# Emission order inside one step of the software pipeline: ranked stages and score-maximum reductions

A Trainium2 kernel in raw Bass, reviewed for correctness before it was run.

## The reference

~~~python
import numpy as np
import jax
import jax.numpy as jnp
def _softmax(x, axis=-1):
    return jax.nn.softmax(x, axis=axis)
def _gelu(x):
    return jax.nn.gelu(x, approximate=True)
def _silu(x):
    return jax.nn.silu(x)
def _sigmoid(x):
    return jax.nn.sigmoid(x)
def _layernorm(x, axis=-1, eps=1e-05):
    m = jnp.mean(x, axis=axis, keepdims=True)
    v = jnp.var(x, axis=axis, keepdims=True)
    return (x - m) / jnp.sqrt(v + eps)
def _scatter_add(tgt, idx, src, axis=0):
    return tgt.at[idx].add(src)
def _segment_sum(src, seg, n):
    return jax.ops.segment_sum(src, seg, n)
kernel_name = 'mk_adaln_d1_jaxref_r8_e8062f'
def setup_inputs(seed: int=0):
    np.random.seed(seed)
    _w = jnp.asarray
    def _L0_attn_setup():
        import jax, jax.numpy as jnp
        import numpy as np
        H = 16
        W = 32
        D_MODEL = 128
        D_FF = 512
        EPS = 1e-05
        def _layernorm(x, g, b):
            mu = jnp.mean(x, axis=-1, keepdims=True)
            var = jnp.mean(jnp.square(x - mu), axis=-1, keepdims=True)
            return (x - mu) * jax.lax.rsqrt(var + EPS) * g + b
        def _sliding_attn(q, k, v, w):
            B, Hh, S, d = q.shape
            nc = S // w
            qc = q.reshape(B, Hh, nc, w, d)
            kp = jnp.pad(k, ((0, 0), (0, 0), (w, w), (0, 0)))
            vp = jnp.pad(v, ((0, 0), (0, 0), (w, w), (0, 0)))
            idx = (jnp.arange(nc) * w)[:, None] + jnp.arange(3 * w)[None, :]
            kc = kp[:, :, idx, :]
            vc = vp[:, :, idx, :]
            scores = jnp.einsum('bhcqd,bhckd->bhcqk', qc, kc)
            q_pos = jnp.arange(nc)[:, None, None] * w + jnp.arange(w)[None, :, None]
            k_pos = jnp.arange(nc)[:, None, None] * w - w + jnp.arange(3 * w)[None, None, :]
            rel = k_pos - q_pos
            valid = (jnp.abs(rel) <= w) & (k_pos >= 0) & (k_pos < S)
            scores = jnp.where(valid[None, None], scores, jnp.float32(-1000000000.0))
            p = jax.nn.softmax(scores, axis=-1)
            out = jnp.einsum('bhcqk,bhckd->bhcqd', p, vc)
            return out.reshape(B, Hh, S, d)
        key = jax.random.key(seed)
        ks = jax.random.split(key, 8)
        B, S = (2, 512)
        src = jax.random.normal(ks[0], (B, S, D_MODEL), dtype=jnp.float32)
        ln1_g = jnp.ones((D_MODEL,), jnp.float32)
        ln1_b = jnp.zeros((D_MODEL,), jnp.float32)
        ln2_g = jnp.ones((D_MODEL,), jnp.float32)
        ln2_b = jnp.zeros((D_MODEL,), jnp.float32)
        W1 = jax.random.normal(ks[1], (D_MODEL, D_FF), jnp.float32) * 0.02
        b1 = jnp.zeros((D_FF,), jnp.float32)
        W2 = jax.random.normal(ks[2], (D_FF, D_MODEL), jnp.float32) * 0.02
        b2 = jnp.zeros((D_MODEL,), jnp.float32)
        return {'src': src, 'ln1_g': ln1_g, 'ln1_b': ln1_b, 'ln2_g': ln2_g, 'ln2_b': ln2_b, 'W1': W1, 'b1': b1, 'W2': W2, 'b2': b2}
    _L0_attn_in = _L0_attn_setup()
    def _L0_ffn_setup():
        import jax, jax.numpy as jnp
        import numpy as np
        TOP_K = 2
        def _ffn(x, w1, b1, w2, b2):
            h = jax.nn.gelu(x @ w1.T + b1, approximate=False)
            return h @ w2.T + b2
        key = jax.random.key(seed)
        ks = jax.random.split(key, 10)
        D, F, E = (128, 512, 8)
        s = 0.02
        return {'x': jax.random.normal(ks[0], (2, 512, D), dtype=jnp.float32), 'gate_w': jax.random.normal(ks[1], (E, D), dtype=jnp.float32) * s, 'w1': jax.random.normal(ks[2], (E, F, D), dtype=jnp.float32) * s, 'b1': jax.random.normal(ks[3], (E, F), dtype=jnp.float32) * s, 'w2': jax.random.normal(ks[4], (E, D, F), dtype=jnp.float32) * s, 'b2': jax.random.normal(ks[5], (E, D), dtype=jnp.float32) * s, 'sw1': jax.random.normal(ks[6], (F, D), dtype=jnp.float32) * s, 'sb1': jax.random.normal(ks[7], (F,), dtype=jnp.float32) * s, 'sw2': jax.random.normal(ks[8], (D, F), dtype=jnp.float32) * s, 'sb2': jax.random.normal(ks[9], (D,), dtype=jnp.float32) * s}
    _L0_ffn_in = _L0_ffn_setup()
    _L0_c = _w((lambda *s: np.random.randn(*s).astype(np.float32) * 0.05)(4, 128))
    _L0_wmod = _w((lambda *s: np.random.randn(*s).astype(np.float32) * 0.05)(128, 6 * 128) * 128 ** (-0.5))
    _d = {'L0_attn_src': _L0_attn_in['src'], 'L0_attn_ln1_g': _L0_attn_in['ln1_g'], 'L0_attn_ln1_b': _L0_attn_in['ln1_b'], 'L0_attn_ln2_g': _L0_attn_in['ln2_g'], 'L0_attn_ln2_b': _L0_attn_in['ln2_b'], 'L0_attn_W1': _L0_attn_in['W1'], 'L0_attn_b1': _L0_attn_in['b1'], 'L0_attn_W2': _L0_attn_in['W2'], 'L0_attn_b2': _L0_attn_in['b2'], 'L0_ffn_gate_w': _L0_ffn_in['gate_w'], 'L0_ffn_w1': _L0_ffn_in['w1'], 'L0_ffn_b1': _L0_ffn_in['b1'], 'L0_ffn_w2': _L0_ffn_in['w2'], 'L0_ffn_b2': _L0_ffn_in['b2'], 'L0_ffn_sw1': _L0_ffn_in['sw1'], 'L0_ffn_sb1': _L0_ffn_in['sb1'], 'L0_ffn_sw2': _L0_ffn_in['sw2'], 'L0_ffn_sb2': _L0_ffn_in['sb2'], 'L0_c': _L0_c, 'L0_wmod': _L0_wmod}
    _x0 = _d['L0_attn_src']
    _d['L0_attn_src'] = jax.random.normal(jax.random.fold_in(jax.random.key(seed), 1), (4, 1024, 128), dtype=_x0.dtype)
    del _x0
    return _d
def reference(L0_attn_src, L0_attn_ln1_g, L0_attn_ln1_b, L0_attn_ln2_g, L0_attn_ln2_b, L0_attn_W1, L0_attn_b1, L0_attn_W2, L0_attn_b2, L0_ffn_gate_w, L0_ffn_w1, L0_ffn_b1, L0_ffn_w2, L0_ffn_b2, L0_ffn_sw1, L0_ffn_sb1, L0_ffn_sw2, L0_ffn_sb2, L0_c, L0_wmod):
    def _L0_attn_ref(src, ln1_g, ln1_b, ln2_g, ln2_b, W1, b1, W2, b2):
        import jax, jax.numpy as jnp
        import numpy as np
        H = 16
        W = 32
        D_MODEL = 128
        D_FF = 512
        EPS = 1e-05
        def _layernorm(x, g, b):
            mu = jnp.mean(x, axis=-1, keepdims=True)
            var = jnp.mean(jnp.square(x - mu), axis=-1, keepdims=True)
            return (x - mu) * jax.lax.rsqrt(var + EPS) * g + b
        def _sliding_attn(q, k, v, w):
            B, Hh, S, d = q.shape
            nc = S // w
            qc = q.reshape(B, Hh, nc, w, d)
            kp = jnp.pad(k, ((0, 0), (0, 0), (w, w), (0, 0)))
            vp = jnp.pad(v, ((0, 0), (0, 0), (w, w), (0, 0)))
            idx = (jnp.arange(nc) * w)[:, None] + jnp.arange(3 * w)[None, :]
            kc = kp[:, :, idx, :]
            vc = vp[:, :, idx, :]
            scores = jnp.einsum('bhcqd,bhckd->bhcqk', qc, kc)
            q_pos = jnp.arange(nc)[:, None, None] * w + jnp.arange(w)[None, :, None]
            k_pos = jnp.arange(nc)[:, None, None] * w - w + jnp.arange(3 * w)[None, None, :]
            rel = k_pos - q_pos
            valid = (jnp.abs(rel) <= w) & (k_pos >= 0) & (k_pos < S)
            scores = jnp.where(valid[None, None], scores, jnp.float32(-1000000000.0))
            p = jax.nn.softmax(scores, axis=-1)
            out = jnp.einsum('bhcqk,bhckd->bhcqd', p, vc)
            return out.reshape(B, Hh, S, d)
        B, S, _ = src.shape
        d_head = D_MODEL // H
        qkv = src.reshape(B, S, H, d_head).transpose(0, 2, 1, 3)
        attn = _sliding_attn(qkv, qkv, qkv, W)
        attn = attn.transpose(0, 2, 1, 3).reshape(B, S, D_MODEL)
        x = _layernorm(src + attn, ln1_g, ln1_b)
        ff = jnp.maximum(x @ W1 + b1, 0.0) @ W2 + b2
        return _layernorm(x + ff, ln2_g, ln2_b)
    def _L0_ffn_ref(x, gate_w, w1, b1, w2, b2, sw1, sb1, sw2, sb2):
        import jax, jax.numpy as jnp
        import numpy as np
        TOP_K = 2
        def _ffn(x, w1, b1, w2, b2):
            h = jax.nn.gelu(x @ w1.T + b1, approximate=False)
            return h @ w2.T + b2
        B, S, D = x.shape
        E = gate_w.shape[0]
        xt = x.reshape(-1, D)
        scores = jax.nn.softmax(xt @ gate_w.T, axis=-1)
        topk_w, topk_idx = jax.lax.top_k(scores, TOP_K)
        out = jnp.zeros_like(xt)
        for e in range(E):
            we = jnp.sum(jnp.where(topk_idx == e, topk_w, 0.0), axis=-1)
            out = out + we[:, None] * _ffn(xt, w1[e], b1[e], w2[e], b2[e])
        out = out + _ffn(xt, sw1, sb1, sw2, sb2)
        return out.reshape(B, S, D)
    x = L0_attn_src
    mod = (_silu(L0_c) @ L0_wmod).reshape(L0_c.shape[0], 6, 1, -1)
    sa, ca, ga, sb, cb, gb = (mod[:, 0], mod[:, 1], mod[:, 2], mod[:, 3], mod[:, 4], mod[:, 5])
    ga = (2 * (ga >= 0) - 1) * jnp.maximum(jnp.abs(ga), 0.25)
    gb = (2 * (gb >= 0) - 1) * jnp.maximum(jnp.abs(gb), 0.25)
    h = _layernorm(x, axis=-1) * (1 + ca) + sa
    x = x + ga * _L0_attn_ref(h, L0_attn_ln1_g, L0_attn_ln1_b, L0_attn_ln2_g, L0_attn_ln2_b, L0_attn_W1, L0_attn_b1, L0_attn_W2, L0_attn_b2)
    h = _layernorm(x, axis=-1) * (1 + cb) + sb
    x = x + gb * _L0_ffn_ref(h, L0_ffn_gate_w, L0_ffn_w1, L0_ffn_b1, L0_ffn_w2, L0_ffn_b2, L0_ffn_sw1, L0_ffn_sb1, L0_ffn_sw2, L0_ffn_sb2)
    return x
_drawn_inputs = setup_inputs
def setup_inputs(seed=0):
    import zlib
    import numpy as np
    out = dict(_drawn_inputs(seed))
    spreads = {'L0_attn_ln1_g': (1.0, 0.2),
     'L0_attn_ln1_b': (0.0, 0.322),
     'L0_attn_ln2_g': (1.0, 0.2),
     'L0_attn_ln2_b': (0.0, 0.288),
     'L0_attn_b1': (0.0, 0.8),
     'L0_attn_b2': (0.0, 0.3)}
    factors = {'L0_attn_W1': 3.68,
     'L0_attn_W2': 2.909,
     'L0_ffn_gate_w': 8.0,
     'L0_ffn_w1': 8.0,
     'L0_ffn_b1': 8.0,
     'L0_ffn_w2': 8.0,
     'L0_ffn_b2': 22.552,
     'L0_ffn_sw1': 4.408,
     'L0_ffn_sb1': 8.0,
     'L0_ffn_sw2': 4.303,
     'L0_ffn_sb2': 8.0}
    for name, (base, spread) in spreads.items():
        noise = np.random.default_rng([zlib.crc32(name.encode()), seed]).standard_normal(out[name].shape)
        drawn = base * np.exp(spread * noise) if base else spread * noise
        out[name] = jnp.asarray(drawn.astype(out[name].dtype))
    for name, factor in factors.items():
        out[name] = (out[name] * factor).astype(out[name].dtype)
    return out
~~~

## The kernel before

This version passed the check below.

Parts that the change does not touch are left out, as marked.

~~~python
from contextlib import ExitStack
import concourse.bass as bass
from concourse import mybir
F32 = mybir.dt.float32
F16 = mybir.dt.float16
BF16 = mybir.dt.bfloat16
I32 = mybir.dt.int32
ALU = mybir.AluOpType
ACT = mybir.ActivationFunctionType
AX = mybir.AxisListType
P = 128
D = 128
F = 512
B = 4
S = 1024
NT = 32
NU = 8
NX = 9
EPS = 1e-5
BIG = -1e9
KB = S + 64
CAP = NT * P + P
ROW = D + 2
NTL = 2 * NT + 7
class Queue:
# ... lines 26 to 31 left out
    def wait(self, *tokens):
        for t in tokens:
            if t is None:
                continue
            sem, v = t
            if self.seen.get(sem, 0) < v:
                self.e.wait_ge(sem, v)
                self.seen[sem] = v
# ... lines 40 to 46 left out
def adaln_block_kernel(nc, src, c_t, wmod, ln1_g, ln1_b, ln2_g, ln2_b, aw1, ab1, aw2, ab2,
                       gate_t, w1_t, b1_t, w2_t, b2_r, out):
    ctx = ExitStack()
    with ctx:
        def sb(name, shape, dt=F32, stack=ctx):
            return stack.enter_context(nc.sbuf_tensor(name, shape, dt))
        def sem(name):
            return ctx.enter_context(nc.semaphore(name))
# ... lines 55 to 59 left out
        V, A, T, G = nc.vector, nc.scalar, nc.tensor, nc.gpsimd
        X = sb("X", [P, NT, D])
        H = sb("H", [P, NT, D])
        MOD = sb("MOD", [P, B, 7, D])
# ... lines 64 to 79 left out
        NSTG = 2
# ... lines 81 to 91 left out
        NSC = 16
# ... lines 93 to 95 left out
        PAY = sb("PAY", [P, 2, 4, 2, ROW], I32)
        RT = sb("RT", [P, 2, 4, 5, 8])
        OO = sb("OO", [P, 2, 2, 4, 8])
        MB = sb("MB", [P, 2, 4, 8], BF16)
        gs = sb("gs", [P, 2, 4, 4])
        gs8 = sb("gs8", [P, 2, 8])
        SLF = sb("SLF", [P, 2, 2, 4])
        SL = sb("SL", [P, 2, 2, 4], I32)
        CAR = sb("CAR", [P, 8])
        CARB = sb("CARB", [P, 8], BF16)
        TOK = sb("TOK", [P, NT, 2], I32)
# ... lines 107 to 114 left out
        ps = [ctx.enter_context(nc.psum_tensor(f"ps{i}", [P, 512], F32)) for i in range(8)]
        SM = ps[0:2]
        ST = ps[2:4]
        MISC = ps[4:8]
# ... lines 119 to 128 left out
        QB = sb("QB", [P, 4, 4, 8, 128], F16, att)
        KS = sb("KS", [P, 4, 2, KB], F16, att)
        QS = sb("QS", [96, 4, F], F16, att)
        PT = sb("PT", [P, 2, 2, F], F32, att)
        VP = sb("VP", [P, 2, 16, 32], F32, att)
        OS = sb("OS", [P, 2, 2, 2, 64], F32, att)
# ... lines 135 to 153 left out
        scr = nc.dram_tensor("scr_heads", (NU, 2, P, F), F16, kind="Internal").ap()
        rows_d = nc.dram_tensor("scr_rows", (8 * CAP + P, ROW), I32, kind="Internal").ap()
        back_d = nc.dram_tensor("scr_back", (2 * NT * P, D), F32, kind="Internal").ap()
# ... lines 157 to 299 left out
        def load_piece(n):
            w, hi, _ = pieces[n]
            i = n % NSTG
            sp.wait(stg_free.get(i))
            s = stg[:, i, :]
            if len(hi.shape) == 3:
# ... lines 306 to 388 left out
        def ln1_c(u):
            ln1_h[u] = transposed(unit(H, u), hTh[:, u % 2, :], [k_hres[u]], [hT_sent.get(u - 2)])
        def ln1_d(u):
            b, i = u // 2, u % 2
            k = remainder(ln1_h[u], hTh[:, i, :], hTl[:, i, :], hT_sent.get(u - 2))
            sp.wait(k)
            d_h[u].start(sp, scr[u, 0], hTh[:, i, :])
            k = hT_sent[u] = d_h[u].start(sp, scr[u, 1], hTl[:, i, :])
            sp.wait(k, qs_free[0], ks_free.get(b - 2))
            off = 32 + F * (u % 2)
            part = [scr[u, hl].rearrange("(g r) n -> r g n", r=32) for hl in range(2)]
# ... lines 400 to 406 left out
        def queries(n):
            u = n // 2
            dv.wait(k_K[u], k_c["qmask"], qb_free.get(n - 4), k_c["b2"])
            q = QS[:, :, 256 * (n % 2):256 * (n % 2) + 256].rearrange("p g (c q) -> p g c q", q=32)
            for h in range(4):
# ... lines 412 to 435 left out
        def smax_reduce(n, c):
            i = c % 2
            dv.wait(k_sm[n, c], mx_free.get(n - 2))
            sm_free[i] = k_mx[n] = dv.sig(V.tensor_reduce(
                mx[:, n % 2, c, :], SM[i][:, 0:384].rearrange("p (g k) -> p g k", g=4), AX.X, ALU.max))
# ... lines 441 to 455 left out
        def maxima_c(n):
# ... lines 457 to 459 left out
            give(i, z)
            sp.wait(z, qb_free.get(n - 4))
            k_m[n] = nmT_free[0] = d_m[n].start(sp, QB[96:97, n % 4].rearrange("p g c x -> p (g c) x"), nmT[:])
        st_free = [None, None]
# ... lines 464 to 467 left out
        def scores(k):
# ... lines 469 to 471 left out
            for hf in range(2):
# ... lines 473 to 480 left out
                if hf == 1 and j == 3:
                    qb_free[n] = t
                ac.wait(t, pt_free.get(k - 2))
                st_free[hf] = k_p[k] = ac.sig(A.activation(PT[:, k % 2, hf, :], ST[hf][:], ACT.Exp))
            i, bank = take()
# ... lines 486 to 490 left out
            if jb == 15:
                ks_free[b] = t
            ac.wait(t, vp_free.get(k - 2), k_c["vp"])
            vo = VP[:, k % 2].rearrange("p (i hh) c -> p i hh c", hh=2)
            for hh in range(2):
# ... lines 496 to 502 left out
        def weigh(k):
# ... lines 504 to 515 left out
            t = pt_free[k] = vp_free[k] = pe.sig(t)
            ac.wait(t, os_free.get(k // 2 - 2))
            k_o[k] = ac.sig(A.activation(OS[:, (k // 2) % 2, :, k % 2, :],
                                         OB[:, 0:128].rearrange("p (r q) -> p r q", r=2), ACT.Copy))
# ... lines 520 to 530 left out
        def attended_b(t):
            i, k = at_held[t]
            o = MISC[i][:, 0:256].rearrange("p (h c) -> p h c", c=16)
            dv.wait(k, at_free.get(t - 2))
            z = dv.sig(V.reciprocal(rden[:, t % 2, :], o[:, :, 8]))
            dv.wait(z)
# ... lines 537 to 544 left out
        class Network:
# ... lines 546 to 551 left out
            def layer1(self, j):
# ... lines 553 to 557 left out
                k = self.k_read = pe.sig(T.matmul(bank[:], self.w1[1][:, cs], self.xhi, start=False, stop=True))
                ac.wait(k, r32_free.get((self.hid > 0, j % 2)), half_free.get(self.hid), k_a)
                ac.sig(A.activation(self.r32[:, j % 2, :], bank[:], self.func, bias=self.bias[:, j:j + 1]))
                self.k_act[j] = ac.sig(A.activation(self.rh[:, j, :], bank[:], self.func,
                                                    bias=self.bias[:, j:j + 1]))
                give(i, self.k_act[j])
            def rest(self, j):
                q = po if j % 2 else dv
                q.wait(self.k_act[j], half_free.get(self.hid))
                self.k_rest[j] = r32_free[self.hid > 0, j % 2] = q.sig(q.e.tensor_tensor(
                    self.rl[:, j, :], self.r32[:, j % 2, :], self.rh[:, j, :], ALU.subtract))
# ... lines 569 to 580 left out
                    k = T.matmul(o, ones16[:], b2l[:, self.brow, :], start=False, stop=True)
                half_free[self.hid] = pe.sig(k)
                return i, half_free[self.hid]
        post = {}
        def ln2_a(u):
            post["r2", u] = ln_stats(8 + u, unit(H, u), [k_att[4 * u + i] for i in range(4)])
        def ln2_b(u):
            Hu = unit(H, u)
            post["x1", u] = ln_apply(8 + u, Hu, Hu, post["r2", u], rows[:, 0, :], rows[:, 1, :])
        xT_free = [None, None]
        def x1_T(u):
            post["x1T", u] = transposed(unit(H, u), xh[:, u % 2, :], [post["x1", u]], [xT_free[u % 2]])
        def x1_lo(u):
            k = remainder(post["x1T", u], xh[:, u % 2, :], xl[:, u % 2, :], xT_free[u % 2])
            post["ff", u] = Network(0, xh[:, u % 2, :], xl[:, u % 2, :], k, (a1h, a1l), ab1c, ACT.Relu, (a2h, a2l), NX,
                                    [k_w[0], k_w[1]])
        def ff_1(u, j):
            post["ff", u].layer1(j)
            xT_free[u % 2] = post["ff", u].k_read
        def ff_r(u, j):
            post["ff", u].rest(j)
        def ff_2(u):
            post["ff2", u] = post["ff", u].layer2()
        def ln3_a(u):
            Hu = unit(H, u)
            i, k = post["ff2", u]
            dv.wait(k)
            z = dv.sig(V.tensor_tensor(Hu, MISC[i][:].rearrange("p (t d) -> p t d", d=D), Hu, ALU.add))
            give(i, z)
            post["r3", u] = ln_stats(16 + u, Hu, [z])
        def ln3_b(u):
            dv.wait(k_xb[u])
            post["x2", u] = ln_apply(16 + u, unit(H, u), unit(H, u), post["r3", u], MOD[:, u // 2, GA, :], unit(X, u),
                                     unit(X, u))
        def ln4_a(u):
            post["r4", u] = ln_stats(24 + u, unit(X, u), [post["x2", u]])
        def ln4_b(u):
            post["h2", u] = ln_apply(24 + u, unit(H, u), unit(X, u), post["r4", u], MOD[:, u // 2, CB1, :],
                                     MOD[:, u // 2, SB, :])
        pay_free = {}
        def payload(u):
            hu = unit(H, u).unsqueeze(2).broadcast_to([P, 4, 2, D])
            ac.wait(post["h2", u], pay_free.get(u - 2))
            post["pay", u] = ac.sig(A.activation(PAY[:, u % 2].bitcast(F32)[:, :, :, 0:D], hu, ACT.Copy))
            po.wait(k_c["tok"], pay_free.get(u - 2))
            post["tok", u] = po.sig(G.tensor_copy(PAY[:, u % 2, :, :, D + 1], TOK[:, 4 * u:4 * u + 4, :]))
        def h2_T(u):
            post["h2T", u] = transposed(unit(H, u), xh[:, u % 2, :], [post["h2", u]], [xT_free[u % 2]])
        def h2_lo(u):
            post["h2l", u] = remainder(post["h2T", u], xh[:, u % 2, :], xl[:, u % 2, :], xT_free[u % 2])
        def gate_scores(u):
            i, bank = take()
            pe.wait(post["h2l", u], k_c["gt"])
            for t in range(4):
                o = bank[:, 8 * t:8 * t + 8]
                cs = slice(128 * t, 128 * t + 128)
                T.matmul(o, xh[:, u % 2, cs], gth[:], start=True, stop=False)
                T.matmul(o, xh[:, u % 2, cs], gtl[:], start=False, stop=False)
                k = T.matmul(o, xl[:, u % 2, cs], gth[:], start=False, stop=True)
            xT_free[u % 2] = pe.sig(k)
            post["lg", u] = i, xT_free[u % 2]
        def step(ins):
            z = dv.sig(ins)
            dv.wait(z)
            return z
        wide = [P, 4, 8]
        k_sl = {}
        def route_a(u):
            s = u % 2
            ex, lg = RT[:, s, :, 0, :], RT[:, s, :, 4, :]
            i, k = post["lg", u]
            dv.wait(k)
            z = step(V.tensor_copy(lg, MISC[i][:, 0:32].rearrange("p (t e) -> p t e", e=8)))
            give(i, z)
            step(V.tensor_reduce(gs[:, s, 0, :], lg, AX.X, ALU.max))
            z = dv.sig(V.tensor_tensor(ex, lg, gs[:, s, 0, :].unsqueeze(2).broadcast_to(wide), ALU.subtract))
            ac.wait(z)
            post["ex", u] = ac.sig(A.activation(ex, ex, ACT.Exp))
        def route_b(u):
            s = u % 2
            ex, eq, p2, pos, lg = (RT[:, s, :, n, :] for n in range(5))
            o1, o2 = OO[:, s, 0], OO[:, s, 1]
            def per_token(n):
                return gs[:, s, n, :].unsqueeze(2).broadcast_to(wide)
            dv.wait(post["ex", u], k_c["code"], pay_free.get(u - 2))
            step(V.tensor_reduce(gs[:, s, 1, :], ex, AX.X, ALU.add))
            step(V.reciprocal(gs[:, s, 2, :], gs[:, s, 1, :]))
            step(V.tensor_tensor(ex, ex, per_token(2), ALU.mult))
            cd = codes[:].unsqueeze(1).broadcast_to(wide)
            w = PAY[:, s].bitcast(F32)[:, :, :, D]
            def first_max(src, dst, weight):
                step(V.tensor_reduce(gs[:, s, 0, :], src, AX.X, ALU.max))
                dv.sig(V.tensor_copy(weight, gs[:, s, 0, :]))
                step(V.tensor_tensor(eq, src, per_token(0), ALU.is_equal))
                step(V.tensor_tensor(eq, eq, cd, ALU.mult))
                step(V.tensor_reduce(gs[:, s, 3, :], eq, AX.X, ALU.max))
                step(V.tensor_tensor(dst, eq, per_token(3), ALU.is_equal))
            first_max(ex, o1, w[:, :, 0])
            step(V.scalar_tensor_tensor(p2, o1, -2.0, ex, ALU.mult, ALU.add))
            first_max(p2, o2, w[:, :, 1])
            post["MB", u] = step(V.tensor_tensor(MB[:, s], o1, o2, ALU.add))
        def route_p(u):
            s = u % 2
            i, bank = take()
            pe.wait(post["MB", u], k_c["lower"], k_c["onesb"], k_c["car"])
            r = bank[:, 0:32].rearrange("p (t e) -> p t e", e=8)
            T.matmul(r, lower[:], MB[:, s], start=True, stop=False, skip_group_check=True)
            for t in range(3):
                T.matmul(r[:, t + 1:4, :], onesb[:], MB[:, s, t, :].unsqueeze(1).broadcast_to([P, 3 - t, 8]),
                         start=False, stop=False, skip_group_check=True)
            post["rank", u] = i, pe.sig(T.matmul(r, onesb[:], CARB[:].unsqueeze(1).broadcast_to(wide),
                                                 start=False, stop=True, skip_group_check=True))
        def route_c(u):
            s = u % 2
            pos = RT[:, s, :, 3, :]
            i, k = post["rank", u]
            dv.wait(k, k_c["code"])
            z = step(V.tensor_tensor(pos, MISC[i][:, 0:32].rearrange("p (t e) -> p t e", e=8),
                                     eoff[:].unsqueeze(1).broadcast_to(wide), ALU.add))
            give(i, z)
            step(V.tensor_tensor(OO[:, s], OO[:, s], pos.unsqueeze(1).broadcast_to([P, 2, 4, 8]), ALU.mult))
            step(V.tensor_reduce(SLF[:, s], OO[:, s], AX.X, ALU.add))
            k_sl[u] = dv.sig(V.tensor_copy(SL[:, s], SLF[:, s]))
            step(V.tensor_reduce(gs8[:, s], MB[:, s].rearrange("p t e -> p e t"), AX.X, ALU.add))
            step(V.tensor_tensor(CAR[:], CAR[:], gs8[:, s], ALU.add))
            k_c["car"] = dv.sig(V.tensor_copy(CARB[:], CAR[:]))
        d_s = [Stream(sem(f"d_s{u}")) for u in range(NU + 1)]
        def scatter(stream, index, row):
            stream.n += 16
            G.indirect_dma_start(rows_d, bass.IndirectOffsetOnAxis(ap=index, axis=0), row, None)\
             .then_inc(stream.sem, 16)
            return (stream.sem, stream.n)
        def dispatch(u, t):
            po.wait(k_sl[u], post["pay", u], post["tok", u])
            for c in range(2):
                k = scatter(d_s[u], SL[:, u % 2, c, t:t + 1], PAY[:, u % 2, t, c, :])
            if t == 3:
                pay_free[u] = k
        SHARED = NX - 1
        def shared_T(u):
            post["sT", u] = transposed(unit(H, u), xsh[:, u % 2, :], [post["h2", u]], [xs_free[u % 2]])
        def shared_lo(u):
            k = remainder(post["sT", u], xsh[:, u % 2, :], xsl[:, u % 2, :], xs_free[u % 2])
            post["sh", u] = Network(1 + u % 2, xsh[:, u % 2, :], xsl[:, u % 2, :], k, (w1h[:, SHARED], w1l[:, SHARED]),
                                    b1c[:, SHARED], ACT.Gelu, (w2c[:, SHARED, :, 0], w2c[:, SHARED, :, 1]), SHARED,
                                    [k_w[2 + 2 * SHARED], k_w[3 + 2 * SHARED]])
        def shared_1(u, j):
            post["sh", u].layer1(j)
            xs_free[u % 2] = post["sh", u].k_read
        def shared_r(u, j):
            post["sh", u].rest(j)
        def shared_2(u):
            post["s2", u] = post["sh", u].layer2()
        def shared_out(u):
            i, k = post["s2", u]
            dv.wait(k)
            z = step(V.tensor_tensor(gsh[:], MISC[i][:].rearrange("p (t d) -> p t d", d=D),
                                     bc(MOD[:, u // 2, GB, :]), ALU.mult))
            give(i, z)
            post["res", u] = step(V.tensor_tensor(unit(X, u), unit(X, u), gsh[:], ALU.add))
        stages = {}
        LATE = {6: {ln3_a: 69, ln3_b: 71, ln4_a: 72, ln4_b: 74, payload: 75, h2_T: 75, h2_lo: 76, gate_scores: 77,
                    route_a: 78, route_b: 79, route_p: 81, route_c: 82, dispatch: 83},
                7: {ln2_a: 68, ln2_b: 70, x1_T: 71, x1_lo: 72, ff_1: 73, ff_r: 74, ff_2: 77, ln3_a: 78, ln3_b: 80,
                    ln4_a: 81, ln4_b: 83, payload: 84, h2_T: 84, h2_lo: 85, gate_scores: 86, route_a: 87,
                    route_b: 88, route_p: 90, route_c: 91, dispatch: 92}}
        def every(period, count, *parts):
            start = {}
            for at, rank, f, *args in parts:
                start.setdefault(f, at)
                for u in range(count):
                    k = at + period * u
                    if period == 8 and f in LATE.get(u, ()):
                        k = LATE[u][f] + at - start[f]
                    stages.setdefault(k, []).append((rank, f, (u, *args)))
        every(8, NU, (-20, 1, ln1_a), (-17, 1, ln1_b), (-16, 2, ln1_c), (-15, 1, ln1_d), (9, 1, residual),
              (11, 1, ln2_a), (12, 1, ln2_b), (13, 2, x1_T), (14, 0, x1_lo),
              *[(15 + 2 * (j // 2), 2, ff_1, j) for j in range(4)],
              *[(16 + 2 * (j // 2), 1, ff_r, j) for j in range(4)],
              (19, 2, ff_2), (20, 0, ln3_a), (22, 1, ln3_b), (23, 1, ln4_a), (24, 1, ln4_b),
              (25, 3, payload), (25, 2, h2_T), (26, 0, h2_lo), (27, 2, gate_scores), (28, 0, route_a),
              (29, 1, route_b), (30, 2, route_p), (31, 0, route_c),
              *[(32 + t, 1, dispatch, t) for t in range(4)])
        every(4, 16, (-11, 0, queries), (-5, 1, maxima_a), (-4, 2, maxima_b), (-3, 0, maxima_c))
        every(2, NT, (3, 2, attended_a), (4, 0, attended_b))
        every(2, len(pieces), (-8, 1, load_piece), (-6, 1, split_piece))
        every(1, B - 1, (-14, 1, lambda n: modulate(n + 1)))
        every(16, B, (4, 1, gates))
        every(3, NU, (67, 2, shared_T), (68, 0, shared_lo),
              *[(69 + j // 2, 2, shared_1, j) for j in range(4)],
              *[(70 + j // 2, 1, shared_r, j) for j in range(4)],
              (72, 2, shared_2), (73, 0, shared_out))
        every(1, 1, (-20, 2, silu), (-18, 1, lambda _: modulate(0)), (-19, 1, constants_a), (-13, 1, constants_b),
              (-14, 1, clear), (-14, 1, rows_b2), (-8, 1, constants_c), (69, 1, lambda _: constants_d(_)),
              (92, 2, lambda _: counts(_)), (93, 0, lambda _: table(_)))
        def run(k):
            if 0 <= k < 64:
                scores(k)
            if 1 <= k <= 64:
                weigh(k - 1)
            if 0 <= k + 8 < 64:
                for c in range(2):
                    smax_reduce((k + 8) // 4, 2 * ((k + 8) % 4) + c)
            for _, f, args in sorted(stages.get(k, []), key=lambda s: s[0]):
                f(*args)
            if 0 <= k + 9 < 64:
                for c in range(2):
                    smax((k + 9) // 4, 2 * ((k + 9) % 4) + c)
        for k in range(-20, 67):
            run(k)
        att.close()
        att_done = [(q.sem, q.n) for q in (pe, dv, ac, po)]
        for q in (dv, ac, po, sp):
            q.wait(*att_done)
        r32s = sb("r32s", [P, 2, F])
        for i in (1, 2):
            hidden.append((sb(f"rh{i}", [P, 4, F], F16), sb(f"rl{i}", [P, 4, F], F16), r32s))
        xsh = sb("xsh", [P, 2, F], F16)
        xsl = sb("xsl", [P, 2, F], F16)
        xs_free = [None, None]
        gsh = sb("gsh", [P, 4, D])
        cnt = sb("cnt", [P, 8])
        t32 = sb("t32", [P, 8, 32])
        i32f = sb("i32f", [P, 32])
        nti = sb("nti", [P, 8])
        tri = sb("tri", [1, 8, 8])
        t64 = sb("t64", [1, 8, 8])
        inc = sb("inc", [1, 8])
        jump = sb("jump", [1, 8])
        NW = (NTL + 7) // 8
        til = sb("til", [1, 8 * NW])
        ge = sb("ge", [1, 8 * NW, 8])
        gj = sb("gj", [1, 8 * NW, 8])
        sums = sb("sums", [1, 2, 8 * NW])
        EID = sb("EID", [1, NW], I32)
        eidf = sb("eidf", [1, NW, 8])
        oct8 = sb("oct8", [1, 8])
        word = sb("word", [1, NW])
        RWI = sb("RWI", [1, 8 * NW], I32)
        padi = sb("padi", [1, 8], I32)
        padf = sb("padf", [1, 8])
        base = sb("base", [1, 8])
        PADR = sb("PADR", [P, ROW], I32)
        NR, NY = 9, 5
        XT = sb("XT", [P, NR, ROW], I32)
        xT = sb("xT", [P, 4, 2, P], F16)
        g32 = sb("g32", [P, 3, F])
        gh = sb("gh", [P, 3, F], F16)
        gl = sb("gl", [P, 3, F], F16)
        ysb = sb("ysb", [P, NY, D])
        YB = sb("YB", [P, NT, D])
        b2s = sb("b2s", [2, NX + 1, D], F16)
        ones2 = sb("ones2", [2, P], F16)
        d_b = Stream(sem("d_b"))
        d_p = Stream(sem("d_p"))
        d_xt = [Stream(sem(f"d_xt{i}")) for i in range(NR)]
        d_y = [Stream(sem(f"d_y{i}")) for i in range(NY)]
        k_e = {}
        def constants_d(_):
            d_b.start(sp, b2s[0:1], b2h[:])
            k_e["b2s"] = d_b.start(sp, b2s[1:2], b2l[:])
            G.iota(i32f[:], pattern=[[P, 32]], base=0, channel_multiplier=0, allow_small_or_imprecise_dtypes=True)
            G.iota(til[:], pattern=[[1, 8 * NW]], base=0, channel_multiplier=0, allow_small_or_imprecise_dtypes=True)
            k_e["i"] = po.sig(G.iota(base[:], pattern=[[CAP, 8]], base=0, channel_multiplier=0,
                                     allow_small_or_imprecise_dtypes=True))
            for n in range(8):
                G.memset(oct8[:, n:n + 1], float(8 ** n))
            z = po.sig(G.memset(tri[:], 1.0))
            k_e["tri"] = select(tri[:], ALU.is_ge, 0.0, 0, [[1, 8], [-1, 8]], 0, z)
            k_e["o2"] = po.sig(G.memset(ones2[:], 1.0))
            z = po.sig(G.memset(PADR[:], 0))
            po.wait(z)
            z = po.sig(G.iota(PADR[:, D + 1:D + 2], pattern=[[0, 1]], base=2 * NT * P, channel_multiplier=1))
            sp.wait(z)
            d_p.start(sp, rows_d[8 * CAP:8 * CAP + P, :], PADR[:])
        def counts(_):
            i, bank = take()
            pe.wait(k_c["car"], k_c["onesb"])
            k_e["cnt"] = i, pe.sig(T.matmul(bank[:, 0:8], onesb[:], CARB[:], start=True, stop=True))
        def table(_):
            i, k = k_e["cnt"]
            dv.wait(k, k_e["i"], k_e["tri"])
            z = step(V.tensor_copy(cnt[:], MISC[i][:, 0:8]))
            give(i, z)
            step(V.tensor_tensor(padf[:], cnt[0:1], base[0:1], ALU.add))
            z = step(V.tensor_copy(padi[:], padf[:]))
            sp.wait(z)
            for e in range(8):
                r = nc.sync.value_load(padi[0:1, e:e + 1], min_val=0, max_val=8 * CAP - P)
                k_e["pads"] = d_p.start(sp, rows_d[bass.ds(r, P), :], PADR[:])
            step(V.tensor_tensor(t32[:], cnt[:].unsqueeze(2).broadcast_to([P, 8, 32]),
                                 i32f[:].unsqueeze(1).broadcast_to([P, 8, 32]), ALU.is_gt))
            step(V.tensor_reduce(nti[:], t32[:], AX.X, ALU.add))
            step(V.tensor_tensor(t64[:], tri[:], nti[0:1].unsqueeze(1).broadcast_to([1, 8, 8]), ALU.mult))
            step(V.tensor_reduce(inc[:], t64[:], AX.X, ALU.add))
            step(V.tensor_scalar(jump[:], nti[0:1], -float(P), float(CAP), ALU.mult, ALU.add))
            tw = [1, 8 * NW, 8]
            step(V.tensor_tensor(ge[:], til[:].unsqueeze(2).broadcast_to(tw),
                                 inc[:].unsqueeze(1).broadcast_to(tw), ALU.is_ge))
            step(V.tensor_reduce(sums[:, 0], ge[:], AX.X, ALU.add))
            flat = eidf[:].rearrange("p w n -> p (w n)")
            step(V.tensor_scalar(flat, sums[:, 0], 7.0, None, ALU.min))
            step(V.tensor_tensor(eidf[:], eidf[:], oct8[:].unsqueeze(1).broadcast_to([1, NW, 8]), ALU.mult))
            step(V.tensor_reduce(word[:], eidf[:], AX.X, ALU.add))
            k_e["eid"] = step(V.tensor_copy(EID[:], word[:]))
            step(V.tensor_tensor(gj[:], ge[:], jump[:].unsqueeze(1).broadcast_to(tw), ALU.mult))
            step(V.tensor_reduce(sums[:, 1], gj[:], AX.X, ALU.add))
            step(V.scalar_tensor_tensor(sums[:, 1], til[:], float(P), sums[:, 1], ALU.mult, ALU.add))
            k_e["rwi"] = step(V.tensor_scalar(RWI[:], sums[:, 1], float(8 * CAP), None, ALU.min))
        for k in range(67, max(stages) + 1):
            run(k)
        TR, M1 = ps[0:2], ps[2:4]
        tr_free, m1_free = {}, {}
        xt_free, xT_free, g_free, gh_free, y_sent = {}, {}, {}, {}, {}
        k_xt, k_hi, k_xT, k_act, k_g, k_y, held = {}, {}, {}, {}, {}, {}, {}
        wflat1 = [w[:].rearrange("p e f -> p (e f)") for w in (w1h, w1l)]
        w2f = w2c[:].rearrange("p e j h d -> p (e j h d)")
        b2f = b2s[:].rearrange("p e d -> p (e d)")
        b1f = b1c[:].rearrange("p e j -> p (e j)")
        words = {}
        def expert(engine, i):
            if (engine, i // 8) not in words:
                words[engine, i // 8] = engine.value_load(EID[0:1, i // 8:i // 8 + 1], min_val=0, max_val=2 ** 24 - 1)
            return (words[engine, i // 8] >> 3 * (i % 8)) & 7
        columns = {}
        sp.wait(k_e["rwi"], k_e["pads"], *[(s.sem, s.n) for s in d_s])
        pe.wait(k_e["eid"], k_e["b2s"], k_e["o2"], *k_w.values())
        ac.wait(k_e["eid"], k_a)
        def fetch(i):
            sp.wait(*xt_free.get(i - NR, []))
            r = nc.sync.value_load(RWI[0:1, i:i + 1], min_val=0, max_val=8 * CAP)
            k_xt[i] = d_xt[i % NR].start(sp, XT[:, i % NR, :], rows_d[bass.ds(r, P), :])
        def turn(i):
            bank = TR[i % 2]
            pe.wait(k_xt[i], tr_free.get(i - 2))
            k = pe.sig(T.transpose(bank[:, 0:P], XT[:, i % NR, 0:D].bitcast(F32), ident[:]))
            ac.wait(k, xT_free.get(i - 4))
            k_hi[i] = ac.sig(A.activation(xT[:, i % 4, 0, :], bank[:, 0:P], ACT.Copy))
        def turn_rest(i):
            dv.wait(k_hi[i], xT_free.get(i - 4))
            k_xT[i] = tr_free[i] = dv.sig(V.tensor_tensor(xT[:, i % 4, 1, :], TR[i % 2][:, 0:P], xT[:, i % 4, 0, :],
                                                          ALU.subtract))
        def first(i):
            e = columns[i] = T.snap(expert(T, i) * F)
            bank = M1[i % 2]
            pe.wait(k_xT[i], m1_free.get(i - 2))
            for j in range(4):
                o = bank[:, 128 * j:128 * j + 128]
                wh = wflat1[0][:, 128 * j:][:, bass.ds(e, 128)]
                wl = wflat1[1][:, 128 * j:][:, bass.ds(e, 128)]
                T.matmul(o, wh, xT[:, i % 4, 0, :], start=True, stop=False)
                T.matmul(o, wh, xT[:, i % 4, 1, :], start=False, stop=False)
                k = T.matmul(o, wl, xT[:, i % 4, 0, :], start=False, stop=True)
            k = xT_free[i] = pe.sig(k)
            e = A.snap(expert(A, i) * 4)
            ac.wait(k, g_free.get(i - 3))
            for j in range(4):
                cs = slice(128 * j, 128 * j + 128)
                z = A.activation(g32[:, i % 3, cs], bank[:, cs], ACT.Gelu, bias=b1f[:, j:][:, bass.ds(e, 1)])
            k_act[i] = m1_free[i] = ac.sig(z)
        def first_rest(i):
            dv.wait(k_act[i], gh_free.get(i - 3))
            z = dv.sig(V.tensor_copy(gh[:, i % 3, :], g32[:, i % 3, :]))
            dv.wait(z)
            k_g[i] = g_free[i] = dv.sig(V.tensor_tensor(gl[:, i % 3, :], g32[:, i % 3, :], gh[:, i % 3, :],
                                                        ALU.subtract))
        def second(i):
            e = T.snap(columns.pop(i) * 2)
            n, bank = take()
            o = bank[:, 0:D]
            pe.wait(k_g[i])
            for j in range(4):
                cs = slice(128 * j, 128 * j + 128)
                T.matmul(bank[:, 0:2 * D], gh[:, i % 3, cs], w2f[:, 2 * D * j:][:, bass.ds(e, 2 * D)],
                         start=(j == 0), stop=False, skip_group_check=True)
                T.matmul(o, gl[:, i % 3, cs], w2f[:, 2 * D * j:][:, bass.ds(e, D)], start=False, stop=False,
                         skip_group_check=True)
            gh_free[i] = pe.sig(T.matmul(o, ones2[:], b2f[:, bass.ds(e >> 3, D)], start=False, stop=True,
                                         skip_group_check=True))
            held[i] = n, gh_free[i]
        def scale(i):
            n, k = held[i]
            ac.wait(k, y_sent.get(i - NY))
            k_y[i] = ac.sig(A.activation(ysb[:, i % NY, :], MISC[n][:, 0:D], ACT.Copy,
                                         scale=XT[:, i % NR, :].bitcast(F32)[:, D:D + 1]))
        def send(i):
            n, _ = held[i]
            y = ysb[:, i % NY, :]
            dv.wait(k_y[i])
            z = dv.sig(V.scalar_tensor_tensor(y, MISC[n][:, D:2 * D], XT[:, i % NR, :].bitcast(F32)[:, D:D + 1], y,
                                              ALU.mult, ALU.add))
            give(n, z)
            po.wait(z)
            s = d_y[i % NY]
            s.n += 16
            G.indirect_dma_start(back_d, bass.IndirectOffsetOnAxis(ap=XT[:, i % NR, D + 1:D + 2], axis=0),
                                 ysb[:, i % NY, :], None, bounds_check=2 * NT * P - 1, oob_is_err=False)\
             .then_inc(s.sem, 16)
            y_sent[i] = (s.sem, s.n)
            xt_free[i] = [k_hi[i], z, y_sent[i]]
        for i in range(NR):
            fetch(i)
        for i in range(NTL + 5):
            for lag, part in ((5, scale), (1, turn_rest), (3, first_rest), (5, send), (0, turn), (2, first), (4, second)):
                if 0 <= i - lag < NTL:
# ... lines 986 to 1005 left out
_ORDER = ["src", "c_t", "wmod", "ln1_g", "ln1_b", "ln2_g", "ln2_b", "aw1", "ab1", "aw2", "ab2",
          "gate_t", "w1_t", "b1_t", "w2_t", "b2_r"]
def kernel(**inputs):
# ... lines 1009 to 1027 left out
    nc = bacc.Bacc("TRN2", target_bir_lowering=False, num_devices=1)
    arrays, args = {}, []
    for name in _ORDER:
        a = np.ascontiguousarray(laid[name])
        arrays[f"in_{name}"] = a
        args.append(nc.dram_tensor(f"in_{name}", a.shape, mybir.dt.from_np(a.dtype), kind="ExternalInput").ap())
    o = nc.dram_tensor("out_0", (4, 1024, 128), mybir.dt.float32, kind="ExternalOutput").ap()
    adaln_block_kernel(nc, *args, o)
    r = run_bass_kernel_spmd(nc, [arrays], core_ids=[0])
    return r.results[0]["out_0"]
~~~

## The change

Each call of `run(k)` issues one pipeline step. The change issues the ranked stages before the vector reductions of the score maxima, and splits them into three passes: rank 1, then rank 0, then ranks 2 and 3. The aim is to start the long rank 1 chains (layer norms, loads, routing) earlier in each step and keep `smax_reduce` next to the `smax` it feeds. The work and the tokens are meant to stay the same, with only the issue order moving.

~~~diff
--- before.py
+++ after.py
@@ -777,13 +777,20 @@
             if 0 <= k < 64:
                 scores(k)
             if 1 <= k <= 64:
                 weigh(k - 1)
+            for r, f, args in sorted(stages.get(k, []), key=lambda s: s[0]):
+                if r == 1:
+                    f(*args)
+            for r, f, args in sorted(stages.get(k, []), key=lambda s: s[0]):
+                if r < 1:
+                    f(*args)
+            for r, f, args in sorted(stages.get(k, []), key=lambda s: s[0]):
+                if r >= 2:
+                    f(*args)
             if 0 <= k + 8 < 64:
                 for c in range(2):
                     smax_reduce((k + 8) // 4, 2 * ((k + 8) % 4) + c)
-            for _, f, args in sorted(stages.get(k, []), key=lambda s: s[0]):
-                f(*args)
             if 0 <= k + 9 < 64:
                 for c in range(2):
                     smax((k + 9) // 4, 2 * ((k + 9) % 4) + c)
         for k in range(-20, 67):
~~~

## The check

The check is the build for the chip, then a run in the instruction-level simulator with its race detector on. The run must end, and the outputs must be finite and agree with the reference within bounds. The ways it can end:

A. it passes
B. a data race: two accesses to the same memory (SBUF, PSUM or DRAM) that nothing orders, a PSUM bank conflict among them
C. a semaphore race: a wait that different increments can meet, or an increment or clear that is not ordered with a wait and can change what the wait sees
D. deadlock or hang: instructions wait on each other for ever, whether the build finds the cycle, the simulator stops, or the run times out
E. NaN or inf turns up in an output or on the way
F. wrong values: finite, but they differ from the reference by more than the check allows
G. a read of memory that was never written or still holds another tile's data, or an access out of bounds
H. the build refuses the kernel: no space, an operand or instruction that the hardware rules do not allow, or a check of the builder such as low-precision accumulation
I. the chip stops the program with an error

## The review, before the run

Synchronisation here is by tokens held in Python dictionaries. A wait uses whatever token is stored when the function is called. Two functions sharing a buffer in one step are therefore ordered by their call order, so every same-step pair whose order flips needs checking. Two kinds flip: rank 0 against rank 1, and `smax_reduce` against every stage.

**QS, rank 0 against rank 1 (least trusted).**
- `QS = sb("QS", [96, 4, F], ...)` has one slot. `queries(n)` reads half of it for unit `n // 2`. `ln1_d(u)` refills it after `sp.wait(k, qs_free[0], ks_free.get(b - 2))`.
- `queries` runs at 4n-11 and `ln1_d` at 8u-15. `queries(2u+1)` falls at 8u-7, and `ln1_d(u+1)` also falls at 8u-7. The first clash is k = -7, between `queries(1)` and `ln1_d(1)`.
- Before, rank 0 put `queries(1)` first, so the refill waited for its read. Now `ln1_d(1)` is called first, and `qs_free[0]` can hold at most the token of `queries(0)`.
- The SP queue may then load unit 1 into QS once the unit 1 remainder and its two scratch stores are done.
- `queries(1)` then reads columns 256 to 511. Its waits are `k_K[0]`, `k_c["qmask"]`, `qb_free.get(-3)` (None) and `k_c["b2"]`; none covers the new load.
- Both sides follow the unit 1 remainder, but nothing orders them against each other. A DMA write and an engine read of the same SBUF bytes are unordered, and this recurs for each later unit. The refill itself is in left-out lines, but the `qs_free[0]` wait and the `part` views of `scr` point to it.

**mx, smax_reduce against maxima_a.**
- `smax_reduce` handles index k+8. For n = 0, columns c = 0..7 are written at k = -8..-5, two per step. `maxima_a(0)` runs at k = -5 and previously followed the last pair.
- It is now issued before c = 6 and 7. `k_mx[n]` is overwritten on each call, so the lookup succeeds and yields the token for c = 5.
- For n = 0 the last two columns are unwritten (NaN). For n ≥ 2 they hold values from n-2. This reaches row 96 of QB and the exponentials.
- If `maxima_a` runs on the vector engine, this is a stale or NaN read in program order, and also a second race, since the waits of the late reductions do not cover it. On another engine it is a second race too.
- It comes two steps later than the QS clash. The QS reload needs roughly two DMA latencies after the remainder. The vector queue meanwhile has `queries(1)` and four reductions before `maxima_a(0)`. The race is probably met first.

**Checked and found safe.**
- Deadlock: every wait names a token already issued in Python order, so no cycle over engine queues can form.
- SM banks: `smax_reduce` at step k takes what `smax` issued at step k-1, and still sets `sm_free` before the `smax` of step k.
- MISC banks: the visible rank 0 gives (`ln3_a`, `route_a`, `route_c`, `attended_b`, `maxima_c`, `shared_out`, `table`) still precede rank 2 takes. Early `modulate` calls sit at k ≤ -12, before any rank 0 stage.
- `xh`/`xl`: `x1_T`, `x1_lo`, `ff_1`, `h2_T`, `h2_lo` and `gate_scores` of units sharing a slot occupy different steps.
- Routing: `route_a` to `dispatch` of one unit are in distinct steps, including LATE units 6 and 7.
- QB: `qb_free[n-4]` is set at step 4n-13, before `queries(n)` at 4n-11.
- Residual: `k_xb[u]` comes from step 8u+9, well before `ln3_b`.
- Tail: `shared_lo`, `shared_r` and `shared_out` of one unit never share a step. `table` at 93 follows `counts` at 92.
- Shapes, dtypes and allocations are untouched, so the build should accept the kernel. No dictionary key is missing in the visible code.

Chances: A 2%, B 74%, C 1%, D 1%, E 10%, F 4%, G 7%, H 1%, I 0%.

Forecast: B.

## The result

The version read memory that it had not written, or went out of bounds.

~~~text
RuntimeError: Attempt to read data for sbuf tensor mx (id: 73) accessed memory that's partially uninitialized
~~~

## The repair

A later version passed the same check. Against the failing version:

~~~diff
--- before.py
+++ after.py
@@ -773,29 +773,29 @@
         every(1, 1, (-20, 2, silu), (-18, 1, lambda _: modulate(0)), (-19, 1, constants_a), (-13, 1, constants_b),
               (-14, 1, clear), (-14, 1, rows_b2), (-8, 1, constants_c), (69, 1, lambda _: constants_d(_)),
               (92, 2, lambda _: counts(_)), (93, 0, lambda _: table(_)))
         def run(k):
             if 0 <= k < 64:
                 scores(k)
             if 1 <= k <= 64:
                 weigh(k - 1)
             for r, f, args in sorted(stages.get(k, []), key=lambda s: s[0]):
+                if r < 1:
+                    f(*args)
+            if 0 <= k + 8 < 64:
+                for c in range(2):
+                    smax_reduce((k + 8) // 4, 2 * ((k + 8) % 4) + c)
+            for r, f, args in sorted(stages.get(k, []), key=lambda s: s[0]):
                 if r == 1:
-                    f(*args)
-            for r, f, args in sorted(stages.get(k, []), key=lambda s: s[0]):
-                if r < 1:
                     f(*args)
             for r, f, args in sorted(stages.get(k, []), key=lambda s: s[0]):
                 if r >= 2:
                     f(*args)
-            if 0 <= k + 8 < 64:
-                for c in range(2):
-                    smax_reduce((k + 8) // 4, 2 * ((k + 8) % 4) + c)
             if 0 <= k + 9 < 64:
                 for c in range(2):
                     smax((k + 9) // 4, 2 * ((k + 9) % 4) + c)
         for k in range(-20, 67):
             run(k)
         att.close()
         att_done = [(q.sem, q.n) for q in (pe, dv, ac, po)]
         for q in (dv, ac, po, sp):
             q.wait(*att_done)
~~~

## Which parts matter

Each of these was run through the same check:

- only the part of the repair at lines 782 to 785 (from `if r == 1:`) of the failing version: failed with a data race ("RaceCondition: Single-core race (core 0) / WRITE(mx) without proper synchronization with prior op WRITE(mx) which is DVE instruction #65, but this WRITE is only synchronized with DVE instructions through #64. / Prior Instruction I-392 : DVE TensorReduce wait:S[s_pe]>=10 out=[dt.float32@mx_set:[[64, 128], [1, 4]]] in=[dt.float32@ps0_set:[[512, 128], [96, 4], [1, 96]]] op=AluOpType.max axis=AxisListType.X  update:S[s_dv]++1")

## Why

**The fault.** The failing version issues the rank 1 stages before `smax_reduce` in the same step. `maxima_a` has rank 1, and it needs the columns of `mx` that `smax_reduce` issues in that very step.

**The arithmetic.** `smax_reduce((k + 8) // 4, 2 * ((k + 8) % 4) + c)` writes `mx[:, n % 2, c, :]`, two columns per step.

- For n = 0 it issues c = 0, 1 at k = -8, c = 2, 3 at -7, c = 4, 5 at -6 and c = 6, 7 at -5.
- `every(4, 16, ..., (-5, 1, maxima_a), ...)` puts `maxima_a(0)` at k = -5.
- In the working kernel the reductions of a step came before all stages, so all eight columns were issued first.
- In the failing version six of eight columns of slot 0 are issued, and c = 6 and 7 have never been written. This fits the message: "accessed memory that's partially uninitialized", on `mx`.

The body of `maxima_a` is left out, so its read of `mx` is inferred. The other candidates come too late to fit: `maxima_b(0)` is at k = -4 and `maxima_c(0)` at -3, when all eight columns have been issued.

**Why no Python error occurs.** `sm_free[i] = k_mx[n] = dv.sig(...)` replaces one token per n at every call. At k = -5 the key `k_mx[0]` exists, but it holds the token of c = 5. A wait on it succeeds and covers only c = 0 to 5.

The fault returns for every n at k = 4n-5. For n = 1 the other slot is also missing columns 6 and 7. From n = 2 on, the slot holds columns 6 and 7 of n-2, which are initialised but stale. The late reductions would also write columns after their reader was issued, and `mx_free.get(n - 2)` does not cover that reader.

**The repair.** The order becomes rank 0, `smax_reduce`, rank 1, ranks 2 and up. The lines that matter are the `smax_reduce` block inserted ahead of `if r == 1:`, together with the deletion of the old block after `if r >= 2:`. `maxima_a(n)` is then issued after c = 6 and 7, and `k_mx[n]` holds the token of c = 7. This cures the fault: it restores the order that the token relies on.

**The partial run.** Applying only the upper part leaves the old block in place, so each reduction is issued twice in a step. The second copy writes the same four elements of `mx` in each partition. Its `dv.wait(k_sm[n, c], mx_free.get(n - 2))` names nothing that covers the first copy. That gives the WRITE(mx) against WRITE(mx) race: the prior write is DVE instruction #65 and the later one is synchronised only through #64. The run shows that the deletion belongs to the repair. It does not show whether that variant would have passed the read of `mx`, because it stopped on the race.

**Not settled.**

- The repair also puts rank 0 back ahead of rank 1. No run tests this separately. `maxima_a` is rank 1, so its read of `mx` does not depend on it.
- Whether rank 1 before rank 0 would race on `QS` (`ln1_d` against `queries`) is neither shown nor refuted.
- Moving only the `smax_reduce` block ahead of the rank 1 pass, old copy deleted and rank 1 still ahead of rank 0, should remove this message (not run). It would leave the `QS` question open.
- Which engine reads `mx` is not shown.

## On a chip

The fault is in the issue order, so it would exist there too: the reader is issued before the last two of eight columns and its token covers neither. It can take them from leftover SBUF bytes for n = 0 and 1, and from n-2 afterwards; on the in-order vector queue it would do so every time, on another engine it would be a matter of timing. As far as the visible lines show, these values go through `nmT` into row 96 of `QB` and so into the exponentials. How far the output would move is not shown by any run, since a shift common to numerator and denominator may partly cancel while a wild one can overflow or underflow.

## The review in hindsight

The review named the cause exactly. Its `mx` section gives k = -5, the missing c = 6 and 7, and the overwritten `k_mx[n]`, yet it forecast B and left G at 7%.

The step that went wrong is: "It comes two steps later than the QS clash. The QS reload needs roughly two DMA latencies after the remainder. The vector queue meanwhile has `queries(1)` and four reductions before `maxima_a(0)`. The race is probably met first." Issue order was taken for the order of failure. The facts in that passage do not support its conclusion. The reload must wait for the stores to `scr` (`sp.wait(k, qs_free[0], ...)`), and the Trainium skill's page "DMA: Bandwidth & Descriptors" puts about 2 µs of fixed cost on each DMA. The `mx` read waits for no such round trip that is visible.

The two suspicions also differed in firmness. Given that `maxima_a` reads `mx`, which is itself in left-out lines, the unwritten columns follow from visible index arithmetic, whereas the `QS` race needs more left-out lines (the reload and where `qs_free[0]` is set) to behave as guessed.

The review further labelled the unwritten columns "(NaN)" and gave E more weight than G. Here the read of the columns of `mx` never written is itself case G, before any NaN can spread. The `QS` argument remains untested.

## What to carry to other kernels

When calls within a pipeline step are reordered, list for each consumer the producers issued in that same step and count how many pieces of the buffer exist when the consumer is issued. A token stored under one key and overwritten by each piece still resolves when the consumer moves ahead of the last piece but stays behind an earlier one, so the lookup does not fail in Python and the wait covers too little. When a block is moved, delete its old copy as well: here the duplicate write was itself a race, even on one engine.
